# A change to a kernel

A Trainium2 kernel in raw Bass. Each change is traced through the code before it is run; then its result is given, and at the end why.

## The inputs

From the reference program:

~~~python
kernel_name = 'mk_perceiver_d1_seqx_r2_0f4abe'
~~~

The reference program's inputs, by name, type and shape:

~~~text
x: float32 [16, 64, 512]
ctx_1024: float32 [16, 512, 512]
L0_xattn_Wq: float32 [512, 512]
L0_xattn_bq: float32 [512]
L0_xattn_Wk: float32 [512, 512]
L0_xattn_bk: float32 [512]
L0_xattn_Wv: float32 [512, 512]
L0_xattn_bv: float32 [512]
L0_attn_x_proj_w: float32 [1024, 512]
L0_attn_dt_proj_w: float32 [1024, 512]
L0_attn_dt_proj_b: float32 [1024]
L0_attn_A_log: float32 [1024, 16]
L0_attn_D: float32 [1024]
L0_attn_B_proj_w: float32 [16, 512]
L0_attn_C_proj_w: float32 [16, 512]
L0_attn_conv_w: float32 [1024, 1, 4]
L0_attn_conv_b: float32 [1024]
L0_attn_out_proj_w: float32 [512, 1024]
L0_ffn_gate_weight: float32 [16, 512]
L0_ffn_e_bias: float32 [16]
L0_ffn_gate_proj: float32 [16, 256, 512]
L0_ffn_up_proj: float32 [16, 256, 512]
L0_ffn_down_proj: float32 [16, 512, 256]
~~~

## The kernel

This version passes the check below. Parts that the changes do not touch are left out, as marked.

~~~python
from contextlib import ExitStack
import concourse.bass as bass
from concourse import mybir
ALU = mybir.AluOpType
ACT = mybir.ActivationFunctionType
F32 = mybir.dt.float32
AX_X = mybir.AxisListType.X
P = 128
D = 512
DC = D // P
T = 64
NB = 16
S_CTX = 512
KEYS = S_CTX // 2
KC = KEYS // P
G = 4
GB = NB // G
GT = GB * T
NT = GT // P
NU = 2 * GB
HALVES = 2
HG = G // HALVES
HT = HG * GT
HNT = HT // P
TI = T // 2
H = 8
DH = D // H
Q = H * TI
QB = Q // P
DI = 1024
NBK = DI // P
NS = 16
SW = NBK * GT
TAPS = 4
E = 16
TOPK = 4
I = 256
IC = I // P
NG = 4
EPS = 1e-5
RESET = 1e30
C_BQ = 0
C_BV = C_BQ + DC
C_DTB = C_BV + DC
C_CW = C_DTB + NBK
C_CB = C_CW + NBK * TAPS
C_D = C_CB + NBK
C_A = C_D + NBK
C_BK = C_A + NBK * NS
C_EB = C_BK + DC * H
C_T4 = C_EB + E
C_T16 = C_T4 + NG * NG
C_ID = C_T16 + E * E
C_END = C_ID + P
def perceiver_block(nc, x, ctx_t, ctx_n, wq_t, wk, wv_t, xp_t, dt_t, bc_t, ow_t, gate_t,
                    eg_t, eu_t, ed_t, params, bc_dram, out):
    with ExitStack() as es:
        def sb(name, cols):
            return es.enter_context(nc.sbuf_tensor(name, [P, cols], F32))
        def sem(name):
            return es.enter_context(nc.semaphore(name))
# ... lines 62 to 73 left out
        QT_ = sb("queries_ctx", NU * DC * Q)
        QT = QT_[:, :].rearrange("p (u c q) -> p u c q", u=NU, c=DC)
        dtw = QT_[:, 0:4096].rearrange("p (c n) -> p c n", c=DC)
        xp = QT_[:, 4096:8192].rearrange("p (c n) -> p c n", c=DC)
        sp_tmp = QT_[:, 0:SW]
        th_tmp = QT_[:, SW:2 * SW]
        MW = 2 * DC * I + IC * D
# ... lines 81 to 89 left out
        prob = [pp_[:, s * 512:(s + 1) * 512].rearrange("p (b k) -> p b k", b=QB) for s in range(2)]
# ... lines 91 to 102 left out
        del_ = sb("delta", 2 * SW)
# ... lines 104 to 110 left out
        XP = GB * (T + TAPS - 1)
# ... lines 112 to 124 left out
        rsum = sb("row_sum", 2 * QB)
        ones8 = sb("ones", 1)
        epsc = sb("eps", 1)
        bank = [es.enter_context(nc.psum_tensor(f"bank{i}", [P, 512], F32)) for i in range(8)]
# ... lines 129 to 137 left out
        dtw_in = sem("dt_w_in")
        xpw_in = sem("xp_w_in")
# ... lines 140 to 144 left out
        act_step = sem("act_step")
# ... lines 146 to 152 left out
        a_full = sem("bankA_full")
        a_free = sem("bankA_free")
        d_full = sem("bankD_full")
        d_free = sem("bankD_free")
        sb8_rdy = sem("qbk_ready")
        s_full = sem("scores_full")
        nm_rdy = sem("neg_max_ready")
        p_exp = sem("probs_exp")
        p_nrm = sem("probs_normed")
        t_full = sem("probsT_full")
        t_copied = sem("probsT_copied")
        x1_rdy = sem("attn_added")
        bc_rdy = sem("bc_ready")
        conv_done = sem("conv_done")
        sp_rdy = sem("softplus_ready")
        tanh_rdy = sem("tanh_ready")
        dl_rdy = sem("delta_ready")
        da_rdy = sem("decay_ready")
        scan_rd = sem("decay_read")
        step_done = sem("scan_step_done")
        gu_full = sem("gate_up_full")
        th_rdy = sem("tanh_gate_ready")
        h_rdy = sem("hidden_ready")
        y_full = sem("y_full")
        y_free = sem("y_free")
        out_rdy = sem("out_ready")
        LEAD = 3
        NORM_A = DC * NT // HNT
        ATTN_A = DC + DC * DC + DC
        PROJ_A = 1 + NBK
        CONV_JOBS = [NORM_A + ATTN_A + NORM_A + 1 + NBK // 2 + g * (2 * NORM_A + ATTN_A + PROJ_A) for g in range(G)]
        last = CONV_JOBS[G - 1] + NBK // 2
        ROUTE_JOBS = [last + (DC + 1) * (h + 1) for h in range(HALVES)]
        class Count:
            n = 0
        def ctx_read(n):
            g = n // NU
            out_before = NT * max(0, g - 1)
            return g * (1 + 2 * NU + NT) + out_before + 1 + 2 * (n % NU + 1)
        block = es.enter_context(nc.Block())
        @block.sync
        def _(sp):
            def load_ctx_t(n):
                if n < G * NU:
                    if n >= 2:
                        sp.wait_ge(s_full, n - 1)
                    sp.dma_start(ctxT[n % 2], ctx_t[n // 2, n % 2].rearrange("(c p) k -> p c k", p=P))\
                      .then_inc(ctxT_in[n % 2], 16)
            def load_ctx_n(n):
                if n < G * NU:
                    if n >= 2:
                        sp.wait_ge(d_full, ctx_read(n - 2))
                    rows = ctx_n[n // 2].rearrange("(j p two) d -> two p j d", p=P, two=2)
                    sp.dma_start(ctxN[n % 2], rows[n % 2]).then_inc(ctxN_in[n % 2], 16)
            def load_proj(g):
                sp.wait_ge(x1_rdy, g + 1)
                sp.dma_start(dtw, dt_t.rearrange("(c p) n -> p c n", p=P)).then_inc(dtw_in, 16)
                sp.dma_start(xp, xp_t.rearrange("(c p) n -> p c n", p=P)).then_inc(xpw_in, 16)
            def store_bc(g):
                sp.wait_ge(bc_rdy, g + 1)
                sp.dma_start(bc_dram[g], bcT).then_inc(bc_out, 16)
                sp.wait_ge(bc_out, 16 * (g + 1))
            def load_bc(k):
                if k >= 2:
                    sp.wait_ge(step_done, k - 1)
                src = bc_dram[k // NS].rearrange("(w s) t -> s w t", w=2)[k % NS]
                sp.dma_start(bcs[k % 2], src.unsqueeze(0).to_broadcast([P, 2, GT])).then_inc(bc_in[k % 2], 16)
            def load_expert(k):
                if k < HALVES * E:
                    e = k % E
                    if k < 2:
                        sp.wait_ge(dl_rdy, G)
                    else:
                        sp.wait_ge(y_full, HNT * (k - 1))
                    sp.dma_start(eg[k % 2], eg_t[e].rearrange("(c p) i -> p c i", p=P)).then_inc(ew_in[k % 2], 16)
                    sp.dma_start(eu[k % 2], eu_t[e].rearrange("(c p) i -> p c i", p=P)).then_inc(ew_in[k % 2], 16)
                    sp.dma_start(ed[k % 2], ed_t[e].rearrange("(c p) d -> p c d", p=P)).then_inc(ew_in[k % 2], 16)
            def store_out(h):
                sp.wait_ge(out_rdy, h + 1)
                sp.dma_start(out[h * HT:(h + 1) * HT].rearrange("(n p) d -> p n d", p=P),
                             xs[:, h * HNT:(h + 1) * HNT, :]).then_inc(out_done, 16)
            sp.dma_start(par[:, :], params).then_inc(par_in, 16)
            x_v = x.rearrange("(n p) d -> p n d", p=P)
            sp.dma_start(xs[:, 0:NT, :], x_v[:, 0:NT, :]).then_inc(x_in, 16)
            sp.dma_start(wq, wq_t.rearrange("(c p) e -> p c e", p=P)).then_inc(wq_in, 16)
            sp.dma_start(wkt, wk.rearrange("(c p) e -> p c e", p=P)).then_inc(wk_in, 16)
            load_ctx_t(0)
            load_ctx_t(1)
            load_ctx_n(0)
            sp.dma_start(wv, wv_t.rearrange("(c p) e -> p c e", p=P)).then_inc(wv_in, 16)
            sp.dma_start(xs[:, NT:, :], x_v[:, NT:, :]).then_inc(xr_in, 16)
            sp.dma_start(bcw, bc_t.rearrange("(c p) e -> p c e", p=P)).then_inc(sw_in, 16)
            sp.dma_start(gwt, gate_t.rearrange("(c p) e -> p c e", p=P)).then_inc(sw_in, 16)
            sp.dma_start(ow, ow_t.rearrange("(k p) d -> p k d", p=P)).then_inc(ow_in, 16)
            for n in range(1, NU + 1):
                load_ctx_t(n + 1)
# ... lines 249 to 276 left out
            store_out(1)
            sp.wait_ge(out_done, 32)
        @block.tensor
        def _(pe):
            ja, jd, norms = Count(), Count(), Count()
            def job_a():
                if ja.n >= 2:
                    pe.wait_ge(a_free, ja.n - 1)
                ja.n += 1
                return bank[6 + (ja.n - 1) % 2]
            def job_d():
                if jd.n >= 2:
                    pe.wait_ge(d_free, jd.n - 1)
                jd.n += 1
                return bank[4 + (jd.n - 1) % 2]
            def norm_transposes(first, n, new):
                norms.n += new
                pe.wait_ge(nrm_rdy, norms.n)
                for c0 in range(0, DC, HNT // n):
                    b = job_a()
                    for c in range(HNT // n):
                        for t in range(n):
                            mm = pe.transpose(b[:, (c * n + t) * P:(c * n + t + 1) * P],
                                              nrm[:, first + t, (c0 + c) * P:(c0 + c + 1) * P], ident)
                    mm.then_inc(a_full, 1)
            def attn_prep(g):
                if g == 0:
                    pe.wait_ge(wq_in, 16)
                pe.wait_ge(a_free, ja.n)
                for m in range(DC):
                    b = job_a()
                    for c in range(DC):
                        mm = pe.matmul(b[:, 0:GT], wq[:, c, m * P:(m + 1) * P], xT[:, c, :],
                                       start=(c == 0), stop=(c == DC - 1))
                    mm.then_inc(a_full, 1)
                pe.wait_ge(a_free, ja.n)
                b = job_d()
                for m in range(DC):
                    mm = pe.matmul(b[0:H, 0:GT], par[:, C_BK + m * H:C_BK + (m + 1) * H], qT[:, m, :],
                                   start=(m == 0), stop=(m == DC - 1))
                mm.then_inc(d_full, 1)
                if g == 0:
                    pe.wait_ge(wk_in, 16)
                for c in range(DC):
                    for mp in range(DC // 2):
                        pair = [job_a(), job_a()]
                        for k in range(2):
                            m = 2 * mp + k
                            for hh in range(2):
                                r = slice(hh * DH, (hh + 1) * DH)
                                mm = pe.matmul(pair[hh][:, k * GT:(k + 1) * GT], wkt[r, m, c * P:(c + 1) * P],
                                               qT[r, m, :], start=True, stop=True)
                                if k == 1:
                                    mm.then_inc(a_full, 1)
                pe.wait_ge(a_free, ja.n)
                pe.wait_ge(sb8_rdy, g + 1)
            def scores(g, k):
                n = g * NU + k
                pe.wait_ge(ctxT_in[n % 2], 16 * (n // 2 + 1))
                if n >= 2:
                    pe.wait_ge(p_exp, n - 1)
                for qb in range(QB):
                    o = bank[n % 2][:, qb * KEYS:(qb + 1) * KEYS]
                    for c in range(DC):
                        pe.matmul(o, QT[:, k, c, qb * P:(qb + 1) * P], ctxT[n % 2][:, c, :], start=(c == 0), stop=False)
                    mm = pe.matmul(o, sb8[:, k, qb * 4:(qb + 1) * 4, :], ones8[0:H, :].to_broadcast([H, KEYS]),
                                   start=False, stop=True)
                mm.then_inc(s_full, 1)
            def probs_t(g, k):
                n = g * NU + k
                pe.wait_ge(p_nrm, n + 1)
                if n >= 2:
                    pe.wait_ge(t_copied, n - 1)
                for j in range(KC):
                    for qb in range(QB):
                        mm = pe.transpose(bank[2 + n % 2][:, j * Q + qb * P:j * Q + (qb + 1) * P],
                                          prob[n % 2][:, qb, j * P:(j + 1) * P], ident)
                mm.then_inc(t_full, 1)
            def weighted_ctx(g, k):
                n = g * NU + k
                pe.wait_ge(t_copied, n + 1)
                pe.wait_ge(ctxN_in[n % 2], 16 * (n // 2 + 1))
                for half in range(2):
                    b = job_d()
                    for cc in range(2):
                        c = 2 * half + cc
                        for j in range(KC):
                            mm = pe.matmul(b[:, cc * Q:(cc + 1) * Q], ctxN[n % 2][:, j, c * P:(c + 1) * P],
                                           probT[n % 2][:, j, :], start=(j == 0), stop=(j == KC - 1))
                    mm.then_inc(d_full, 1)
            def attention(g):
                attn_prep(g)
                scores(g, 0)
                for k in range(NU):
                    if k + 1 < NU:
                        scores(g, k + 1)
                    if k >= 1:
                        weighted_ctx(g, k - 1)
                    probs_t(g, k)
                weighted_ctx(g, NU - 1)
                if g == 0:
                    pe.wait_ge(wv_in, 16)
                pe.wait_ge(d_free, jd.n)
                for m in range(DC):
                    b = job_a()
                    for hh in range(2):
                        h = 2 * m + hh
                        for c in range(DC):
                            mm = pe.matmul(b[hh * DH:(hh + 1) * DH, 0:GT], wv[:, c, h * DH:(h + 1) * DH],
                                           QT[:, :, c, h * TI:(h + 1) * TI], start=(c == 0), stop=(c == DC - 1))
                    mm.then_inc(a_full, 1)
                pe.wait_ge(a_free, ja.n)
                for t in range(NT):
                    b = job_d()
                    for m in range(DC):
                        mm = pe.transpose(b[:, m * P:(m + 1) * P], qT[:, m, t * P:(t + 1) * P], ident)
                    mm.then_inc(d_full, 1)
            def projections(g):
                if g == 0:
                    pe.wait_ge(sw_in, 32)
                pe.wait_ge(a_free, ja.n)
                b = job_a()
                for c in range(DC):
                    mm = pe.matmul(b[0:2 * NS, 0:GT], bcw[:, c, :], xT[:, c, :], start=(c == 0), stop=(c == DC - 1))
                mm.then_inc(a_full, 1)
                for w, landed in ((dtw, dtw_in), (xp, xpw_in)):
                    pe.wait_ge(landed, 16 * (g + 1))
                    for k in range(0, NBK, 2):
                        b = job_a()
                        for kk in range(2):
                            for c in range(DC):
                                mm = pe.matmul(b[:, kk * GT:(kk + 1) * GT], w[:, c, (k + kk) * P:(k + kk + 1) * P],
                                               xT[:, c, :], start=(c == 0), stop=(c == DC - 1))
                        mm.then_inc(a_full, 1)
            def out_proj(g):
                if g == 0:
                    pe.wait_ge(ow_in, 16)
                if g == G - 1:
                    pe.wait_ge(y_free, HNT * E)
                pe.wait_ge(step_done, NS * (g + 1))
                for t in range(NT):
                    b = job_d()
                    for k in range(NBK):
                        mm = pe.matmul(b[:, :], acc[:, k, t * P:(t + 1) * P], ow[:, k, :],
                                       start=(k == 0), stop=(k == NBK - 1))
                    mm.then_inc(d_full, 1)
            def route():
                norm_transposes(0, HNT, 1)
                pe.wait_ge(a_free, ja.n)
                b = job_a()
                for t in range(HNT):
                    for c in range(DC):
                        mm = pe.matmul(b[:, t * E:(t + 1) * E], xTm[:, c, t * P:(t + 1) * P], gwt[:, c, :],
                                       start=(c == 0), stop=(c == DC - 1))
                mm.then_inc(a_full, 1)
            def gate_up(n):
                k, i = n // IC, n % IC
                if i == 0:
                    pe.wait_ge(ew_in[k % 2], 48 * (k // 2 + 1))
                if n >= 2:
                    pe.wait_ge(h_rdy, n - 1)
                for w, o in ((eg, 0), (eu, 1)):
                    for c in range(DC):
                        mm = pe.matmul(bank[2 * (n % 2) + o][:, :], w[k % 2][:, c, i * P:(i + 1) * P], xTm[:, c, :],
                                       start=(c == 0), stop=(c == DC - 1))
                mm.then_inc(gu_full, 1)
            def down(k):
                pe.wait_ge(h_rdy, IC * (k + 1))
                if k % E > 0:
                    pe.wait_ge(y_free, HNT * k)
                else:
                    pe.wait_ge(d_free, jd.n)
                    pe.wait_ge(a_free, ja.n)
                for t in range(HNT):
                    for i in range(IC):
                        mm = pe.matmul(bank[4 + t][:, :], hc[k % 2][:, i, t * P:(t + 1) * P], ed[k % 2][:, i, :],
                                       start=(i == 0), stop=(i == IC - 1))
                    mm.then_inc(y_full, 1)
            def experts(h):
                gate_up(h * E * IC)
                gate_up(h * E * IC + 1)
                for k in range(h * E, (h + 1) * E):
                    if (k + 1) % E:
                        gate_up(IC * (k + 1))
                    down(k)
                    if (k + 1) % E:
                        gate_up(IC * (k + 1) + 1)
# ... lines 464 to 468 left out
            projections(0)
            norm_transposes(NT, NT, 0)
            for g in range(G - 1):
                attention(g + 1)
                norm_transposes(0, NT, 2 if g + 2 < G else 1)
                projections(g + 1)
                out_proj(g)
                if g + 2 < G:
                    norm_transposes(NT, NT, 0)
            route()
            experts(0)
            out_proj(G - 1)
            route()
            experts(1)
        @block.scalar
        def _(act):
            ja, chain, norms = Count(), Count(), Count()
            def step(ins):
                chain.n += 1
                ins.then_inc(act_step, 1)
                act.wait_ge(act_step, chain.n)
            def job_a():
                ja.n += 1
                act.wait_ge(a_full, ja.n)
                return bank[6 + (ja.n - 1) % 2]
            def norm_std(n):
                norms.n += 1
                act.wait_ge(var_rdy, norms.n)
                act.activation(rstd[:, 0:n], mv[:, 0:n, 1], ACT.Sqrt, bias=epsc[:, 0:1]).then_inc(std_rdy, 1)
            def norm_copy(dst, n):
                flat = dst.rearrange("p c t -> p (c t)")
                for c in range(DC * n // HNT):
                    b = job_a()
                    act.activation(flat[:, c * 512:(c + 1) * 512], b[:, :], ACT.Copy).then_inc(a_free, 1)
            def attn_prep(g):
                for m in range(DC):
                    b = job_a()
                    o = qT[:, m, :].rearrange("p (b two i) -> p b i two", two=2, i=TI)
                    act.activation(o, b[:, 0:GT].rearrange("p (b i two) -> p b i two", two=2, i=TI), ACT.Identity,
                                   bias=par[:, C_BQ + m:C_BQ + m + 1], scale=DH ** -0.5).then_inc(a_free, 1)
                lead = list(range(2, LEAD + 2)) if g > 0 else []
                for c in range(DC):
                    q = QT[:, :, c, :].rearrange("p u (mp k hh i) -> p mp hh k u i", mp=2, k=2, hh=2)
                    for mp in range(DC // 2):
                        for hh in range(2):
                            b = job_a()
                            act.activation(q[:, mp, hh], b[:, :].rearrange("p (k u i) -> p k u i", k=2, u=NU),
                                           ACT.Copy).then_inc(a_free, 1)
                    if lead:
                        scan_decay(g - 1, lead.pop(0))
            def exps(n):
                act.wait_ge(nm_rdy, n + 1)
                if n >= 2:
                    act.wait_ge(t_full, n - 1)
                for qb in range(QB):
                    ins = act.activation(prob[n % 2][:, qb, :], bank[n % 2][:, qb * KEYS:(qb + 1) * KEYS], ACT.Exp,
                                         bias=nmax[:, n % 2 * QB + qb:n % 2 * QB + qb + 1],
                                         accum_out=rsum[:, n % 2 * QB + qb:n % 2 * QB + qb + 1])
                ins.then_inc(p_exp, 1)
            def copy_probs(n):
                act.wait_ge(t_full, n + 1)
                if n >= 2:
                    act.wait_ge(d_full, ctx_read(n - 2))
                act.activation(probT[n % 2].rearrange("p j q -> p (j q)"), bank[2 + n % 2][:, :], ACT.Copy)\
                   .then_inc(t_copied, 1)
            def attn_end():
                for m in range(DC):
                    b = job_a()
                    o = qT[:, m, :].rearrange("p (b i two) -> p b i two", two=2, i=TI)
                    act.activation(o, b[:, 0:GT].rearrange("p (b two i) -> p b i two", two=2, i=TI), ACT.Identity,
                                   bias=par[:, C_BV + m:C_BV + m + 1]).then_inc(a_free, 1)
            def proj_bc(g):
                b = job_a()
                act.activation(bcT, b[0:2 * NS, 0:GT], ACT.Copy).then_inc(a_free, 1)
                act.wait_ge(a_free, ja.n)
                act.nop().then_inc(bc_rdy, 1)
            def proj_dt(g, k0):
                b = job_a()
                for k in range(2):
                    ins = act.activation(dlt[g % 2][:, k0 + k, :], b[:, k * GT:(k + 1) * GT], ACT.Identity,
                                         bias=par[:, C_DTB + k0 + k:C_DTB + k0 + k + 1])
                ins.then_inc(a_free, 1)
            def proj_x(g, k0):
                n = g * NBK // 2 + k0 // 2
                b = job_a()
                act.wait_ge(pad_rdy, 1)
                if n >= 2:
                    act.wait_ge(conv_done, n - 1)
                act.activation(xi[n % 2][:, :, TAPS - 1:], b[:, :].rearrange("p (k t) -> p k t", t=T), ACT.Copy)\
                   .then_inc(a_free, 1)
            def softplus(g):
                step(act.activation(sp_tmp, del_s[g % 2], ACT.Abs))
                step(act.activation(sp_tmp, sp_tmp, ACT.Exp, scale=-1.0))
                act.activation(sp_tmp, sp_tmp, ACT.Ln, bias=1.0).then_inc(sp_rdy, 1)
            def silu(g):
                act.wait_ge(conv_done, (g + 1) * NBK // 2)
                act.activation(th_tmp, u_s[g % 2], ACT.Tanh, scale=0.5).then_inc(tanh_rdy, 1)
            def scan_decay(g, j):
                n = g * NS + j
                if j == 0:
                    act.wait_ge(dl_rdy, g + 1)
                if n >= 2:
                    act.wait_ge(scan_rd, n - 1)
                for k in range(NBK):
                    c = C_A + k * NS + j
                    ins = act.activation(dA[n % 2][:, k * GT:(k + 1) * GT], dlt[g % 2][:, k, :], ACT.Exp,
                                         scale=par[:, c:c + 1])
                ins.then_inc(da_rdy, 1)
            def gate_tanh(n):
                act.wait_ge(gu_full, n + 1)
                if n >= 2:
                    act.wait_ge(h_rdy, n - 1)
                act.activation(th[n % 2], bank[2 * (n % 2)][:, :], ACT.Tanh, scale=0.5).then_inc(th_rdy, 1)
            def route():
                norm_std(HNT)
                norm_copy(xTm, HNT)
                b = job_a()
                act.activation(lg, b[:, 0:HNT * E], ACT.Exp, scale=-1.0).then_inc(a_free, 1)
            def projections(g):
                late = list(range(LEAD + NU + 2, NS)) if g > 0 else []
                norm_std(NT)
                norm_copy(xT, NT)
                proj_bc(g)
                for k in range(0, NBK, 2):
                    proj_dt(g, k)
                for k in range(0, NBK, 2):
                    proj_x(g, k)
                    if late:
                        scan_decay(g - 1, late.pop(0))
                assert not late
                softplus(g)
                silu(g)
                if g + 1 < G:
                    norm_copy(xT, NT)
            act.wait_ge(par_in, 16)
            act.activation(par[:, C_A:C_A + NBK * NS], par[:, C_A:C_A + NBK * NS], ACT.Exp).then_inc(aexp, 1)
            act.wait_ge(ones_rdy, 1)
            norm_std(NT)
            norm_copy(xT, NT)
            attn_prep(0)
            for k in range(NU):
                exps(k)
                copy_probs(k)
            attn_end()
            norm_std(NT)
            projections(0)
            for g in range(G - 1):
                scan_decay(g, 0)
                scan_decay(g, 1)
                attn_prep(g + 1)
                for k in range(NU):
                    n = (g + 1) * NU + k
                    exps(n)
                    scan_decay(g, LEAD + k + 2)
                    copy_probs(n)
                attn_end()
                if g + 2 < G:
                    norm_std(NT)
                projections(g + 1)
            route()
            scan_decay(G - 1, 0)
            scan_decay(G - 1, 1)
            for n in range(E * IC):
# ... lines 632 to 638 left out
        def _(dve):
            jd, chain, norms = Count(), Count(), Count()
            def step(ins):
                chain.n += 1
                ins.then_inc(dve_step, 1)
                dve.wait_ge(dve_step, chain.n)
            def job_d():
                jd.n += 1
                dve.wait_ge(d_full, jd.n)
                return bank[4 + (jd.n - 1) % 2]
            def norm(tile0, n, slot):
# ... lines 650 to 654 left out
                norms.n += 1
                ins.then_inc(var_rdy, 1)
                dve.wait_ge(std_rdy, norms.n)
                step(dve.reciprocal(rstd[:, 0:n], rstd[:, 0:n]))
                for t in range(n):
                    ins = dve.tensor_scalar(nrm[:, slot + t, :], tiles[t], mv[:, t, 0:1], rstd[:, t:t + 1],
                                            ALU.subtract, ALU.mult)
                ins.then_inc(nrm_rdy, 1)
                dve.wait_ge(nrm_rdy, norms.n)
            def key_bias(g):
                b = job_d()
                dve.wait_ge(bc_out, 16 * g) if g else None
                v = b[0:H, 0:GT].rearrange("p (u i) -> p u i", u=NU).unsqueeze(2).to_broadcast([H, NU, H, TI])
                m = ident[0:H, 0:H].unsqueeze(1).unsqueeze(3).to_broadcast([H, NU, H, TI])
                dve.tensor_tensor(sb8, v, m, ALU.mult).then_inc(d_free, 1)
                dve.wait_ge(d_free, jd.n)
                dve.nop().then_inc(sb8_rdy, 1)
            def neg_max(n):
                dve.wait_ge(s_full, n + 1)
                dve.tensor_reduce(nmax[:, n % 2 * QB:(n % 2 + 1) * QB],
                                  bank[n % 2][:, :].rearrange("p (b k) -> p b k", b=QB), AX_X, ALU.max,
                                  negate=True).then_inc(nm_rdy, 1)
            def normalise(n):
                dve.wait_ge(p_exp, n + 1)
                r = rsum[:, n % 2 * QB:(n % 2 + 1) * QB]
                step(dve.reciprocal(r, r))
                for qb in range(QB):
                    ins = dve.tensor_scalar(prob[n % 2][:, qb, :], prob[n % 2][:, qb, :], r[:, qb:qb + 1], None, ALU.mult)
                ins.then_inc(p_nrm, 1)
            def keep_ctx(k):
                for half in range(2):
                    b = job_d()
                    dve.tensor_copy(QT[:, k, 2 * half:2 * half + 2, :].rearrange("p c q -> p (c q)"), b[:, :])\
                       .then_inc(d_free, 1)
            def add_tiles(g):
                for t in range(NT):
                    b = job_d()
                    tile = xs[:, g * NT + t, :]
                    dve.tensor_tensor(tile, tile, b[:, :], ALU.add).then_inc(d_free, 1)
                dve.wait_ge(d_free, jd.n)
            def conv(g, k0):
                n = g * NBK // 2 + k0 // 2
                dve.wait_ge(a_free, CONV_JOBS[g] + k0 // 2 + 1)
                for q in range(TAPS):
                    for kk in range(2):
# ... lines 700 to 707 left out
                    if q < TAPS - 1:
                        step(ins)
                ins.then_inc(conv_done, 1)
            def scan_inputs(g):
                d = del_s[g % 2]
                dve.wait_ge(sp_rdy, g + 1)
                step(dve.scalar_tensor_tensor(out=d, in0=d, scalar=0.0, in1=sp_tmp, op0=ALU.max, op1=ALU.add))
                dve.wait_ge(tanh_rdy, g + 1)
                step(dve.scalar_tensor_tensor(out=th_tmp, in0=th_tmp, scalar=1.0, in1=u_s[g % 2],
                                              op0=ALU.add, op1=ALU.mult))
                step(dve.scalar_tensor_tensor(out=u_s[g % 2], in0=th_tmp, scalar=0.5, in1=d,
                                              op0=ALU.mult, op1=ALU.mult))
            def y_start(g):
                for k in range(NBK):
                    ins = dve.tensor_scalar(acc[:, k, :], th_tmp[:, k * GT:(k + 1) * GT], par[:, C_D + k:C_D + k + 1],
                                            0.5, ALU.mult, ALU.mult)
                step(ins)
                first = dlt[g % 2].rearrange("p k (b t) -> p (k b) t", t=T)[:, :, 0:1]
                dve.memset(first, RESET).then_inc(dl_rdy, 1)
                dve.wait_ge(dl_rdy, g + 1)
            def scan_step(g, j):
                n = g * NS + j
                h = hs_[:, :]
                h3 = h.rearrange("p (k t) -> p k t", k=NBK)
                bs, cs = (bcs[n % 2][:, w, :].unsqueeze(1).to_broadcast([P, NBK, GT]) for w in range(2))
                dve.wait_ge(bc_in[n % 2], 16 * (n // 2 + 1))
                step(dve.tensor_tensor(h3, u[g % 2], bs, ALU.mult))
                dve.wait_ge(da_rdy, n + 1)
                dve.tensor_tensor_scan(h, dA[n % 2], h, 0.0, ALU.mult, ALU.add).then_inc(scan_rd, 1)
                dve.wait_ge(scan_rd, n + 1)
                step(dve.tensor_tensor(h3, h3, cs, ALU.mult))
                dve.tensor_tensor(acc_[:, :], acc_[:, :], h, ALU.add).then_inc(step_done, 1)
                dve.wait_ge(step_done, n + 1)
            def rank(out, v, n, tie):
# ... lines 742 to 754 left out
            def route(h):
                if h == 0:
                    dve.wait_ge(bc_out, 16 * G)
                norm(h * HNT, HNT, 0)
                dve.wait_ge(a_free, ROUTE_JOBS[h])
                tie4, tie16 = par[:, C_T4:C_T4 + NG * NG], par[:, C_T16:C_T16 + E * E]
                eb = par[:, C_EB:C_EB + E].unsqueeze(1).to_broadcast([P, HNT, E])
                step(dve.tensor_scalar(sc, lg, 1.0, None, ALU.add))
                step(dve.reciprocal(sc, sc))
                tiles = lambda v: v.rearrange("p (t e) -> p t e", t=HNT)
                step(dve.tensor_tensor(tiles(sfc), tiles(sc), eb, ALU.add))
                f = sfc.rearrange("p (r k) -> p r k", k=E // NG)
                m = [gs[:, k * HNT * NG:(k + 1) * HNT * NG] for k in range(4)]
                x0, x1, x2, x3 = (f[:, :, k] for k in range(4))
                dve.tensor_tensor(m[0], x0, x1, ALU.max)
                dve.tensor_tensor(m[1], x2, x3, ALU.max)
                dve.tensor_tensor(m[2], x0, x1, ALU.add)
                step(dve.tensor_tensor(m[3], x2, x3, ALU.add))
                step(dve.tensor_tensor(m[0], m[0], m[1], ALU.add))
                step(dve.tensor_tensor(m[2], m[2], m[3], ALU.max))
                step(dve.tensor_tensor(m[0], m[0], m[2], ALU.max))
                rank(m[1], tiles(m[0]), NG, tie4)
                step(dve.tensor_scalar(m[1], m[1], 2.0, None, ALU.is_lt))
                step(dve.tensor_tensor(f, f, m[1].unsqueeze(2).to_broadcast([P, HNT * NG, E // NG]), ALU.mult))
                rank(lg, tiles(sfc), E, tie16)
                step(dve.tensor_scalar(lg, lg, float(TOPK), None, ALU.is_lt))
                step(dve.tensor_tensor(sc, sc, lg, ALU.mult))
                den = gs[:, 0:HNT]
                step(dve.tensor_reduce(den, tiles(sc), AX_X, ALU.add))
                step(dve.tensor_scalar(den, den, 1e-20, None, ALU.add))
                step(dve.reciprocal(den, den))
                step(dve.tensor_scalar(den, den, 0.5, None, ALU.mult))
                step(dve.tensor_tensor(tiles(comb_[:, :]), tiles(sc), den.unsqueeze(2).to_broadcast([P, HNT, E]), ALU.mult))
            def hidden(n):
                k, i = n // IC, n % IC
                dve.wait_ge(th_rdy, n + 1)
                if i == 0 and k >= 2:
                    dve.wait_ge(y_full, HNT * (k - 1))
                o = hc[k % 2][:, i, :]
                step(dve.scalar_tensor_tensor(out=o, in0=th[n % 2], scalar=1.0, in1=bank[2 * (n % 2)][:, :],
                                              op0=ALU.add, op1=ALU.mult))
                dve.tensor_tensor(o, o, bank[2 * (n % 2) + 1][:, :], ALU.mult).then_inc(h_rdy, 1)
            def add_expert(k):
                for t in range(HNT):
                    tile = xs[:, (k // E) * HNT + t, :]
                    dve.wait_ge(y_full, HNT * k + t + 1)
                    dve.scalar_tensor_tensor(out=tile, in0=bank[4 + t][:, :], scalar=comb_[:, t * E + k % E:t * E + k % E + 1],
                                             in1=tile, op0=ALU.mult, op1=ALU.add).then_inc(y_free, 1)
                dve.wait_ge(y_free, HNT * (k + 1))
            def experts(h):
                hidden(h * E * IC)
                hidden(h * E * IC + 1)
                for k in range(h * E, (h + 1) * E):
                    if h == 0:
                        scan_step(G - 1, k)
                    if (k + 1) % E:
                        hidden(IC * (k + 1))
                    add_expert(k)
                    if (k + 1) % E:
                        hidden(IC * (k + 1) + 1)
                dve.nop().then_inc(out_rdy, 1)
            dve.memset(epsc[:, :], EPS)
            dve.memset(ones8[:, :], 1.0).then_inc(ones_rdy, 1)
            for s in range(2):
                ins = dve.memset(xi[s][:, :, 0:TAPS - 1], 0.0)
            ins.then_inc(pad_rdy, 1)
            dve.wait_ge(par_in, 16)
            step(dve.tensor_scalar(par[:, C_BQ:C_BQ + DC], par[:, C_BQ:C_BQ + DC], DH ** -0.5, None, ALU.mult))
            dve.wait_ge(aexp, 1)
            step(dve.tensor_scalar(par[:, C_A:C_A + NBK * NS], par[:, C_A:C_A + NBK * NS], -1.0, None, ALU.mult))
            dve.wait_ge(x_in, 16)
            norm(0, NT, 0)
            key_bias(0)
            for k in range(NU):
                neg_max(k)
                normalise(k)
                if k >= 1:
                    keep_ctx(k - 1)
            keep_ctx(NU - 1)
            add_tiles(0)
            dve.nop().then_inc(x1_rdy, 1)
            dve.wait_ge(xr_in, 16)
            norm(NT, NT, NT)
            norm(0, NT, 0)
            for k in range(0, NBK, 2):
                conv(0, k)
            scan_inputs(0)
            y_start(0)
            for g in range(G - 1):
                for s in range(LEAD):
                    if s == 1:
                        key_bias(g + 1)
                    scan_step(g, s)
                for k in range(NU):
                    n = (g + 1) * NU + k
                    neg_max(n)
                    scan_step(g, LEAD + k)
                    normalise(n)
                    if k >= 1:
                        keep_ctx(k - 1)
                keep_ctx(NU - 1)
                scan_step(g, LEAD + NU)
                add_tiles(g + 1)
                dve.nop().then_inc(x1_rdy, 1)
                if g + 2 < G:
                    norm((g + 2) * NT, NT, NT)
                norm((g + 1) * NT, NT, 0)
                for k in range(0, NBK, 2):
                    if LEAD + NU + 1 + k // 2 < NS:
# ... lines 864 to 873 left out
def kernel(**inputs):
# ... lines 875 to 878 left out
    def cols(v, n):
        return v.reshape(n, P, -1).transpose(1, 0, 2).reshape(P, -1)
# ... lines 881 to 905 left out
    for name, v in data.items():
        v = np.ascontiguousarray(v)
        arrays[f"in_{name}"] = v
        args.append(nc.dram_tensor(f"in_{name}", v.shape, F32, kind="ExternalInput").ap())
    args.append(nc.dram_tensor("bc_scratch", (G, 2 * NS, GT), F32, kind="Internal").ap())
    args.append(nc.dram_tensor("out_0", (G * GT, D), F32, kind="ExternalOutput").ap())
# ... lines 912 to 915 left out
~~~

## The check

Each version is built for the chip and then run in the instruction-level simulator with its race detector on. The run must end, and the outputs must be finite and agree with the reference within bounds. A version can fail by a data race, a semaphore race, a deadlock, NaN or inf, wrong values, a read of memory that it has not written, or a refusal by the build. The simulator fills memory that was never written with NaN and refuses most reads of bytes that still belong to an earlier tile.

## Change 1, to the kernel above

~~~diff
--- before.py
+++ after.py
@@ -158,6 +158,7 @@
         s_full = sem("scores_full")
         nm_rdy = sem("neg_max_ready")
         p_exp = sem("probs_exp")
+        sum_rdy = sem("sum_inverted")
         p_nrm = sem("probs_normed")
         t_full = sem("probsT_full")
         t_copied = sem("probsT_copied")
@@ -176,19 +177,18 @@
         y_full = sem("y_full")
         y_free = sem("y_free")
         out_rdy = sem("out_ready")
-        LEAD = 3
+        LEAD = 5
         NORM_A = DC * NT // HNT
-        ATTN_A = DC + DC * DC + DC
+        ATTN_A = DC + DC * DC + 2 * NU + DC
         PROJ_A = 1 + NBK
-        CONV_JOBS = [NORM_A + ATTN_A + NORM_A + 1 + NBK // 2 + g * (2 * NORM_A + ATTN_A + PROJ_A) for g in range(G)]
-        last = CONV_JOBS[G - 1] + NBK // 2
+        GROUP_A = 2 * NORM_A + ATTN_A + PROJ_A
+        CONV_JOBS = [NORM_A + ATTN_A + NORM_A + 1 + g * GROUP_A for g in range(G)]
+        last = CONV_JOBS[G - 1] + NBK
         ROUTE_JOBS = [last + (DC + 1) * (h + 1) for h in range(HALVES)]
         class Count:
             n = 0
         def ctx_read(n):
-            g = n // NU
-            out_before = NT * max(0, g - 1)
-            return g * (1 + 2 * NU + NT) + out_before + 1 + 2 * (n % NU + 1)
+            return NORM_A + n // NU * GROUP_A + DC + DC * DC + 2 * (n % NU + 1)
         block = es.enter_context(nc.Block())
         @block.sync
         def _(sp):
@@ -201,13 +201,13 @@
             def load_ctx_n(n):
                 if n < G * NU:
                     if n >= 2:
-                        sp.wait_ge(d_full, ctx_read(n - 2))
+                        sp.wait_ge(a_full, ctx_read(n - 2))
                     rows = ctx_n[n // 2].rearrange("(j p two) d -> two p j d", p=P, two=2)
                     sp.dma_start(ctxN[n % 2], rows[n % 2]).then_inc(ctxN_in[n % 2], 16)
             def load_proj(g):
                 sp.wait_ge(x1_rdy, g + 1)
+                sp.dma_start(xp, xp_t.rearrange("(c p) n -> p c n", p=P)).then_inc(xpw_in, 16)
                 sp.dma_start(dtw, dt_t.rearrange("(c p) n -> p c n", p=P)).then_inc(dtw_in, 16)
-                sp.dma_start(xp, xp_t.rearrange("(c p) n -> p c n", p=P)).then_inc(xpw_in, 16)
             def store_bc(g):
                 sp.wait_ge(bc_rdy, g + 1)
                 sp.dma_start(bc_dram[g], bcT).then_inc(bc_out, 16)
@@ -357,13 +357,13 @@
                 pe.wait_ge(t_copied, n + 1)
                 pe.wait_ge(ctxN_in[n % 2], 16 * (n // 2 + 1))
                 for half in range(2):
-                    b = job_d()
+                    b = job_a()
                     for cc in range(2):
                         c = 2 * half + cc
                         for j in range(KC):
                             mm = pe.matmul(b[:, cc * Q:(cc + 1) * Q], ctxN[n % 2][:, j, c * P:(c + 1) * P],
                                            probT[n % 2][:, j, :], start=(j == 0), stop=(j == KC - 1))
-                    mm.then_inc(d_full, 1)
+                    mm.then_inc(a_full, 1)
             def attention(g):
                 attn_prep(g)
                 scores(g, 0)
@@ -376,7 +376,7 @@
                 weighted_ctx(g, NU - 1)
                 if g == 0:
                     pe.wait_ge(wv_in, 16)
-                pe.wait_ge(d_free, jd.n)
+                pe.wait_ge(a_free, ja.n)
                 for m in range(DC):
                     b = job_a()
                     for hh in range(2):
@@ -399,7 +399,7 @@
                 for c in range(DC):
                     mm = pe.matmul(b[0:2 * NS, 0:GT], bcw[:, c, :], xT[:, c, :], start=(c == 0), stop=(c == DC - 1))
                 mm.then_inc(a_full, 1)
-                for w, landed in ((dtw, dtw_in), (xp, xpw_in)):
+                for w, landed in ((xp, xpw_in), (dtw, dtw_in)):
                     pe.wait_ge(landed, 16 * (g + 1))
                     for k in range(0, NBK, 2):
                         b = job_a()
@@ -472,9 +472,9 @@
                 attention(g + 1)
                 norm_transposes(0, NT, 2 if g + 2 < G else 1)
                 projections(g + 1)
-                out_proj(g)
                 if g + 2 < G:
                     norm_transposes(NT, NT, 0)
+                out_proj(g)
             route()
             experts(0)
             out_proj(G - 1)
@@ -507,6 +507,8 @@
                     act.activation(o, b[:, 0:GT].rearrange("p (b i two) -> p b i two", two=2, i=TI), ACT.Identity,
                                    bias=par[:, C_BQ + m:C_BQ + m + 1], scale=DH ** -0.5).then_inc(a_free, 1)
                 lead = list(range(2, LEAD + 2)) if g > 0 else []
+                if len(lead) > DC:
+                    scan_decay(g - 1, lead.pop(0))
                 for c in range(DC):
                     q = QT[:, :, c, :].rearrange("p u (mp k hh i) -> p mp hh k u i", mp=2, k=2, hh=2)
                     for mp in range(DC // 2):
@@ -516,6 +518,7 @@
                                            ACT.Copy).then_inc(a_free, 1)
                     if lead:
                         scan_decay(g - 1, lead.pop(0))
+                assert not lead
             def exps(n):
                 act.wait_ge(nm_rdy, n + 1)
                 if n >= 2:
@@ -525,10 +528,21 @@
                                          bias=nmax[:, n % 2 * QB + qb:n % 2 * QB + qb + 1],
                                          accum_out=rsum[:, n % 2 * QB + qb:n % 2 * QB + qb + 1])
                 ins.then_inc(p_exp, 1)
+            def normalise(n):
+                act.wait_ge(sum_rdy, n + 1)
+                for qb in range(QB):
+                    ins = act.activation(prob[n % 2][:, qb, :], prob[n % 2][:, qb, :], ACT.Copy,
+                                         scale=rsum[:, n % 2 * QB + qb:n % 2 * QB + qb + 1])
+                ins.then_inc(p_nrm, 1)
+            def keep_ctx(k):
+                for half in range(2):
+                    b = job_a()
+                    act.activation(QT[:, k, 2 * half:2 * half + 2, :].rearrange("p c q -> p (c q)"), b[:, :], ACT.Copy)\
+                       .then_inc(a_free, 1)
             def copy_probs(n):
                 act.wait_ge(t_full, n + 1)
                 if n >= 2:
-                    act.wait_ge(d_full, ctx_read(n - 2))
+                    act.wait_ge(a_full, ctx_read(n - 2))
                 act.activation(probT[n % 2].rearrange("p j q -> p (j q)"), bank[2 + n % 2][:, :], ACT.Copy)\
                    .then_inc(t_copied, 1)
             def attn_end():
@@ -563,17 +577,31 @@
             def silu(g):
                 act.wait_ge(conv_done, (g + 1) * NBK // 2)
                 act.activation(th_tmp, u_s[g % 2], ACT.Tanh, scale=0.5).then_inc(tanh_rdy, 1)
-            def scan_decay(g, j):
+            def scan_decay(g, j, first=0, end=NBK):
                 n = g * NS + j
-                if j == 0:
+                if j == 0 and first == 0:
                     act.wait_ge(dl_rdy, g + 1)
-                if n >= 2:
+                if n >= 2 and first == 0:
                     act.wait_ge(scan_rd, n - 1)
-                for k in range(NBK):
+                for k in range(first, end):
                     c = C_A + k * NS + j
                     ins = act.activation(dA[n % 2][:, k * GT:(k + 1) * GT], dlt[g % 2][:, k, :], ACT.Exp,
                                          scale=par[:, c:c + 1])
-                ins.then_inc(da_rdy, 1)
+                if end == NBK:
+                    ins.then_inc(da_rdy, 1)
+            def attention_units(g):
+                for k in range(NU):
+                    n = g * NU + k
+                    exps(n)
+                    if g > 0:
+                        scan_decay(g - 1, LEAD + k + 2, 0, NBK // 2)
+                    normalise(n)
+                    if k >= 1:
+                        keep_ctx(k - 1)
+                    if g > 0:
+                        scan_decay(g - 1, LEAD + k + 2, NBK // 2)
+                    copy_probs(n)
+                keep_ctx(NU - 1)
             def gate_tanh(n):
                 act.wait_ge(gu_full, n + 1)
                 if n >= 2:
@@ -590,12 +618,12 @@
                 norm_copy(xT, NT)
                 proj_bc(g)
                 for k in range(0, NBK, 2):
-                    proj_dt(g, k)
-                for k in range(0, NBK, 2):
                     proj_x(g, k)
                     if late:
                         scan_decay(g - 1, late.pop(0))
                 assert not late
+                for k in range(0, NBK, 2):
+                    proj_dt(g, k)
                 softplus(g)
                 silu(g)
                 if g + 1 < G:
@@ -606,9 +634,7 @@
             norm_std(NT)
             norm_copy(xT, NT)
             attn_prep(0)
-            for k in range(NU):
-                exps(k)
-                copy_probs(k)
+            attention_units(0)
             attn_end()
             norm_std(NT)
             projections(0)
@@ -616,11 +642,7 @@
                 scan_decay(g, 0)
                 scan_decay(g, 1)
                 attn_prep(g + 1)
-                for k in range(NU):
-                    n = (g + 1) * NU + k
-                    exps(n)
-                    scan_decay(g, LEAD + k + 2)
-                    copy_probs(n)
+                attention_units(g + 1)
                 attn_end()
                 if g + 2 < G:
                     norm_std(NT)
@@ -674,18 +696,6 @@
                 dve.tensor_reduce(nmax[:, n % 2 * QB:(n % 2 + 1) * QB],
                                   bank[n % 2][:, :].rearrange("p (b k) -> p b k", b=QB), AX_X, ALU.max,
                                   negate=True).then_inc(nm_rdy, 1)
-            def normalise(n):
-                dve.wait_ge(p_exp, n + 1)
-                r = rsum[:, n % 2 * QB:(n % 2 + 1) * QB]
-                step(dve.reciprocal(r, r))
-                for qb in range(QB):
-                    ins = dve.tensor_scalar(prob[n % 2][:, qb, :], prob[n % 2][:, qb, :], r[:, qb:qb + 1], None, ALU.mult)
-                ins.then_inc(p_nrm, 1)
-            def keep_ctx(k):
-                for half in range(2):
-                    b = job_d()
-                    dve.tensor_copy(QT[:, k, 2 * half:2 * half + 2, :].rearrange("p c q -> p (c q)"), b[:, :])\
-                       .then_inc(d_free, 1)
             def add_tiles(g):
                 for t in range(NT):
                     b = job_d()
@@ -725,13 +735,19 @@
                 first = dlt[g % 2].rearrange("p k (b t) -> p (k b) t", t=T)[:, :, 0:1]
                 dve.memset(first, RESET).then_inc(dl_rdy, 1)
                 dve.wait_ge(dl_rdy, g + 1)
-            def scan_step(g, j):
+            def invert_sums(n):
+                dve.wait_ge(p_exp, n + 1)
+                rs = rsum[:, n % 2 * QB:(n % 2 + 1) * QB]
+                dve.reciprocal(rs, rs).then_inc(sum_rdy, 1)
+            def scan_step(g, j, unit=None):
                 n = g * NS + j
                 h = hs_[:, :]
                 h3 = h.rearrange("p (k t) -> p k t", k=NBK)
                 bs, cs = (bcs[n % 2][:, w, :].unsqueeze(1).to_broadcast([P, NBK, GT]) for w in range(2))
                 dve.wait_ge(bc_in[n % 2], 16 * (n // 2 + 1))
                 step(dve.tensor_tensor(h3, u[g % 2], bs, ALU.mult))
+                if unit is not None:
+                    invert_sums(unit)
                 dve.wait_ge(da_rdy, n + 1)
                 dve.tensor_tensor_scan(h, dA[n % 2], h, 0.0, ALU.mult, ALU.add).then_inc(scan_rd, 1)
                 dve.wait_ge(scan_rd, n + 1)
@@ -827,10 +843,7 @@
             key_bias(0)
             for k in range(NU):
                 neg_max(k)
-                normalise(k)
-                if k >= 1:
-                    keep_ctx(k - 1)
-            keep_ctx(NU - 1)
+                invert_sums(k)
             add_tiles(0)
             dve.nop().then_inc(x1_rdy, 1)
             dve.wait_ge(xr_in, 16)
@@ -848,11 +861,7 @@
                 for k in range(NU):
                     n = (g + 1) * NU + k
                     neg_max(n)
-                    scan_step(g, LEAD + k)
-                    normalise(n)
-                    if k >= 1:
-                        keep_ctx(k - 1)
-                keep_ctx(NU - 1)
+                    scan_step(g, LEAD + k, n)
                 scan_step(g, LEAD + NU)
                 add_tiles(g + 1)
                 dve.nop().then_inc(x1_rdy, 1)
~~~

### Trace

1. Hunks in order.
- New semaphore `sum_rdy`.
- `LEAD` 3→5; `ATTN_A` gains `2 * NU`; new `GROUP_A`; `CONV_JOBS`, `last`, `ctx_read` recounted on `a_full`/`a_free`.
- `load_ctx_n` waits on `a_full`.
- `load_proj` loads `xp` before `dtw`.
- PE `weighted_ctx` uses `job_a` (banks 6/7), `a_full`.
- PE waits `a_free` before the `wv` matmuls.
- PE `projections`: `xp` jobs before `dtw` jobs.
- PE: `out_proj(g)` after `norm_transposes(NT, NT, 0)`.
- ACT `attn_prep`: one extra `scan_decay`, an assert.
- ACT gains `normalise` (`prob`, `rsum`, `p_nrm`) and `keep_ctx` (`QT`, `a_free`); `copy_probs` waits `a_full`.
- `scan_decay` split in halves; `attention_units`.
- ACT `projections`: `proj_x` before `proj_dt`.
- DVE loses `normalise`, `keep_ctx`; gains `invert_sums`, called in `scan_step`.

2. Constants: DC=4, NT=2, HNT=4, NU=8, NBK=8, QB=2. NORM_A=2, ATTN_A=40, PROJ_A=9, GROUP_A=53. Does PE issue DC*DC prep jobs? Per c, 2 values of mp × 2 `job_a` = 4, so 16; with 4 query jobs, 16 context jobs and 4 `wv` jobs this gives 40. `ctx_read(0)`=2+4+16+2=24, the second half-job of unit 0. `ctx_read(7)`=38. `ctx_read(8)`=77: group 0 uses 2+40+2+9=53, then norm 2, prep 20, unit 2. `ctx_read(31)`=2+159+20+16=197. `CONV_JOBS[0]`=45: jobs 43-44 norm, 45 bc, 46-49 x, matching `CONV_JOBS[g] + k0 // 2 + 1`. `CONV_JOBS[3]`=204, `last`=212 (4 x, 4 dt); `ROUTE_JOBS`=217, 222, five jobs per route. All counts agree.

3. A-job order. ACT in `attention_units` takes A jobs only in `keep_ctx(0..7)`, then `attn_end`; PE makes them in `weighted_ctx(0..7)`, then `wv`. Both now go bc, x, dt. D jobs per group are key bias, 2 transposes, 2 `out_proj`; their relative order is unchanged on PE and DVE.

4. Scan step coverage. ACT: steps 0,1; `lead`=[2..6], 5>4 pops one, four more in the c loop, assert holds; units cover 7..14; `late`=[15]. DVE: 0..4, 5..12, 13, then the printed condition `LEAD + NU + 1 + k // 2 < NS` admits 14, 15. `da_rdy` rises once per step, on the half with `end == NBK`; the `scan_rd` wait sits on the first half and blocks the second by program order.

5. Cycle in the unit loop? Unit k, ACT: `exps` needs `neg_max(n)`; first half of decay 7+k needs the scan of step 5+k. DVE does `neg_max(n)`, then in step 5+k `invert_sums` (needs only `p_exp` n+1), then the scan, needing `da_rdy` of step 5+k, finished by ACT in prep (k=0,1) or unit k-2. `normalise` then has `sum_rdy`. `keep_ctx(k-1)` needs `weighted_ctx(k-1)`, which PE issues after `scores(k+1)`; that needs `p_exp >= n`, and `t_copied` from unit k-1. `copy_probs(n)` needs `probs_t(k)`, after `weighted_ctx(k-1)`, whose banks were freed by `keep_ctx(k-2)`. No cycle for k=0, 4 or 7. In prep, decay 2 needs scan 0, which DVE runs before `key_bias`; decay 3 needs scan 1, after `key_bias(g + 1)`, whose D job needs only the four query copies, already done. The chain advances.

6. Cycle in projections? Decay 15 after `proj_x(g, 0)` needs scan 13, done before `add_tiles`. `proj_x` third trip needs `conv_done` of trip one, which on DVE sits near step 14, whose decay came from unit 7. `out_proj(g)` now follows `norm_transposes(NT, NT, 0)`, whose two jobs wait on dt jobs being freed; ACT frees those without DVE's later `add_tiles`. ACT's `norm_copy` follows `silu`, needing `conv_done` only. Nothing closes a loop.

7. `prob` and `rsum`. `normalise` reads `prob` after `sum_rdy >= n+1`, which follows `p_exp >= n+1`; `p_exp` sits on the last Exp, and the Trainium skill, "PSUM — Partial Sum Buffer", gives ScalarE a strict FIFO queue. `exps(n+2)` rewrites both slots after `t_full >= n+1`, behind `p_nrm` n+1. The `scale` operand is a [128,1] fp32 SBUF pointer, which the Trainium skill, "ScalarE: Activation LUTs", lists as allowed for scale; whether Copy in particular restricts it, the Trainium skill does not say.

8. `keep_ctx(k)` overwrites `QT[:, k]`, read by `scores(g, k)`. Its `a_full` job was produced by PE matmuls issued after those scores, and matmuls complete in program order. The earlier ACT write from prep was awaited by PE through `a_free`. The `wv` matmuls read all of `QT` after `pe.wait_ge(a_free, ja.n)`, which replaces the removed `d_free` wait. `load_proj` waits `x1_rdy`, behind the transposes that follow `wv`. Closed.

9. Aliases: SW=2048, so `sp_tmp` and `th_tmp` lie in `QT_[:, 0:4096]` = `dtw`. PE now reads `dtw` last. `softplus` writes `sp_tmp` after `a_full` for the last dt job; `silu` follows those waits too. That holds.

10. `dlt` writes then `softplus`. Before, four `proj_x` trips with `job_a` waits lay between. Those `a_full` waits carried order: PE issued x job j only after `pe.wait_ge(a_free, ja.n - 1)`, so ACT's wait for the second x job (PE waited `a_free` ≥ last dt job) proved every `dlt` write complete. Now the code runs `proj_dt(g, k)` four times and directly `step(act.activation(sp_tmp, del_s[g % 2], ACT.Abs))`. For g=0: dt jobs are 50..53. ACT's last wait is `a_full >= 53`; PE issued job 53 after `a_free >= 51`. So writes of jobs 52 and 53, `dlt[0][:, 4..7, :]`, are covered by no wait on ACT when Abs issues. `ins.then_inc(a_free, 1)` is followed by no `act.wait_ge(a_free, ...)`, unlike `proj_bc`.

11. Is `del_s` the same memory as `dlt`? The definitions are in the omitted lines 104-110, and are not guessed at. The printed use ties them: `del_ = sb("delta", 2 * SW)`; `scan_inputs` rewrites `d = del_s[g % 2]` with the softplus, and `y_start` and `scan_decay` then use `dlt[g % 2]` as that value; no other printed line writes `del_s` before Abs. Abs therefore reads bytes written by the instruction just before it on the same engine. The Trainium skill, "VectorE: DVE Perf Modes", warns that a same-engine read-after-write needs a semaphore and reports a stale ScalarE result used by the next op. The kernel's own `step` chain inside `softplus` exists for this. This is an unordered write→read on SBUF, present at group 0 on every schedule.

12. Remaining places. `proj_dt(g)` overwrites `dlt[g % 2]` last used by group g-2, long finished through `scan_rd` waits. `invert_sums` touches only `rsum`, independent of its neighbours on `h`. One extra semaphore and no new buffer need no space sum. `conv`, `norm`, `rank`, `kernel` are partly left out and the finding does not rest on them.

13. Weighing: counts, job order and waits show no deadlock or semaphore fault; a refusal of Copy with a pointer scale is possible but unsupported. The certain fault is step 10-11: Abs in `softplus(0)` reads `del_s[0]` with the last `proj_dt` writes unordered. The forecast is a data race reported at the first group.

Verdict before the run: it fails with a data race (chance of passing: 14 in 100).

### Result

The version failed with a data race.

~~~text
RaceCondition: Single-core race (core 0)
READ(delta) without proper synchronization with prior op WRITE(delta) which is Activation instruction #98, but this READ is only synchronized with Activation instructions through #97.
Prior Instruction I-3620 : ACT Activation wait:S[bankA_full]>=52 out=[dt.float32@delta_set+1024:[[4096, 128], [1, 256]]] in=[dt.float32@bank7_set:[[512, 128], [1, 256]], dt.float32@params_set+12:[[640, 128], [1, 1]], 1, 0] func=ActivationFunctionType.Identity 
Current Instruction I-3625 : ACT Activation out=[dt.float32@queries_ctx_set:[[8192, 128], [1, 2048]]] in=[dt.float32@delta_set:[[4096, 128], [1, 2048]], 0, 1, 0] func=ActivationFunctionType.Abs  update:S[act_step]++1
~~~

## Trying a fix

Step 10 found it. ACT instruction #98, I-3620, handles dt job 52 and writes `delta` from column 1024 (`k` = 4). Abs, I-3625, reads columns 0 to 2047, synchronized only through #97. ACT must wait for its own `a_free` count before `softplus(g)`, in every group.

~~~diff
--- before.py
+++ after.py
@@ -625,4 +625,5 @@
                 for k in range(0, NBK, 2):
                     proj_dt(g, k)
+                act.wait_ge(a_free, ja.n)
                 softplus(g)
                 silu(g)
~~~

Each ACT job raises `a_free` once, and `proj_dt` does so on its second write, so the count 53 in group 0 covers all of `dlt`. ACT raises the count itself before waiting, so no cycle arises. The run had passed group 0's `normalise`, so Copy with a pointer scale was accepted. The risk left is a later group: the left-out load order under `LEAD` = 5, or a deadlock over scan steps. The printed counts agree. Chance of passing: 87 in 100.

The patched version passed the check.

The pass confirms that this wait was the only repair the check needed, and that no later group or left-out line held a second fault for it to find. The patched version was not run on a chip. The patch cures the fault: it gives up only the start of Abs before the last `dlt` write completes, and keeps every part of the change. The printed code shows no other place that needs the wait.

## Why change 1 failed

The deciding rule comes from the message: a read must be synchronized with an earlier write even on the same engine. The page cited in step 11 agrees.

In the kernel before the change `proj_x` came between. PE issued the second x job only after `a_free` had reached the last dt job, and ScalarE's `a_full` wait for that x job inherited the order.

On a chip the case is not run. That page measured stale same-engine reads for VectorE results and a ScalarE accumulator output, not for a plain ScalarE output whose unordered columns, 1024 onward, are read late in a 2048-column pass.

The trace in hindsight. Steps 10 and 11 decided it, and both hold. Step 11 inferred that `del_s` and `dlt` alias without their definitions; the message confirms it, since both accesses are to `delta`.

Step 4 assumed that the left-out loop body runs scan steps 14 and 15, and step 6 leaned on the partly left-out `conv`.

The patched version differs from the failing one only by the added wait. Its pass shows that the build accepts `ACT.Copy` with a pointer `scale`, the doubt of steps 7 and 13, and that the simulator meets no deadlock.

To carry over. When jobs on one engine are reordered so that a producer lands directly before its same-engine reader, count which completion the last wait implies through the other engine's `a_free` wait. With two banks in rotation, the last two jobs are left uncovered.
